# A change to a kernel

A Trainium2 kernel in raw Bass for eight cores. Each change is traced through the code before it is run; then its result is given, and at the end why.

## The inputs

From the reference program:

~~~python
kernel_name = 'mk_xattn_ffn_d2_seqx_r8_0dd54a'
~~~

The reference program's inputs, by name, type and shape, before any split over the cores:

~~~text
x: float32 [8, 256, 256]
ctx_2048: float32 [8, 64, 256]
L0_xattn_ln_w: float32 [256]
L0_xattn_ln_b: float32 [256]
L0_xattn_wq: float32 [2048, 256]
L0_xattn_wq_scale: float32 []
L0_xattn_q_in_scale: float32 [256]
L0_xattn_wqx: float32 [2048, 256]
L0_xattn_wqx_scale: float32 []
L0_xattn_qx_in_scale: float32 [256]
L0_xattn_wk: float32 [1024, 256]
L0_xattn_wk_scale: float32 []
L0_xattn_k_in_scale: float32 [256]
L0_xattn_wv: float32 [1024, 256]
L0_xattn_wv_scale: float32 []
L0_xattn_v_in_scale: float32 [256]
L0_xattn_w_kv_x: float32 [2048, 256]
L0_xattn_qln_w: float32 [128]
L0_xattn_qln_b: float32 [128]
L0_xattn_kln_w: float32 [128]
L0_xattn_kln_b: float32 [128]
L0_xattn_qxln_w: float32 [128]
L0_xattn_qxln_b: float32 [128]
L0_xattn_kxln_w: float32 [128]
L0_xattn_kxln_b: float32 [128]
L0_xattn_wproj: float32 [256, 4096]
L0_xattn_proj_w_scale: float32 []
L0_xattn_proj_in_scale: float32 []
L0_xattn_proj_smooth: float32 [4096]
L0_ffn_expert_bias: float32 [8]
L0_ffn_gate_w: float32 [8, 256]
L0_ffn_w1: float32 [8, 128, 256]
L0_ffn_w2: float32 [8, 256, 128]
L0_ffn_w3: float32 [8, 128, 256]
L0_ffn_sw1: float32 [128, 256]
L0_ffn_sw2: float32 [256, 128]
L0_ffn_sw3: float32 [128, 256]
L1_xattn_wq: float32 [256, 256]
L1_xattn_bq: float32 [256]
L1_xattn_wkv: float32 [512, 256]
L1_xattn_bkv: float32 [512]
L1_xattn_wp: float32 [256, 256]
L1_xattn_bp: float32 [256]
L1_ffn_select_weight: float32 [8, 256, 8]
L1_ffn_select_mean_diff: float32 [8, 256]
L1_ffn_imp_center: float32 [8]
L1_ffn_imp_slope: float32 [8]
L1_ffn_lora_update: float32 [8, 256, 8]
L1_ffn_lora_degen: float32 [8, 256, 8]
L1_ffn_bias_w: float32 [8, 256]
L1_ffn_debias_w: float32 [8, 256]
~~~

## The kernel

This version passes the check below. Parts that the changes do not touch are left out, as marked.

~~~python
import concourse.bass as bass
from concourse import mybir
from contextlib import ExitStack
import numpy as np
F32 = mybir.dt.float32
F32R = mybir.dt.float32r
BF16 = mybir.dt.bfloat16
F16 = mybir.dt.float16
U16 = mybir.dt.uint16
U32 = mybir.dt.uint32
ALU = mybir.AluOpType
ACT = mybir.ActivationFunctionType
AX = mybir.AxisListType
CORES = 8
B, S, SC, D, HD = 1, 256, 64, 256, 128
G, NH = 8, 16
KT = D // 128
TT = S // 128
NG = G * HD
EPS = 1e-5
FP8_MAX = 448.0
HEAD_SCALE = 1.0 / float(np.sqrt(HD))
Q_IN, QX_IN, K_IN, V_IN = range(4)
FP8_SHIFT = 2.0 ** 8
FP8_TOP = FP8_MAX / FP8_SHIFT
FP8_TIES = 1.5 * 2.0 ** 30
class Ticks:
    def __init__(self, engine, semaphore):
        self.engine, self.semaphore, self.count = engine, semaphore, 0
    def tick(self, instruction):
        self.count += 1
        return instruction.then_inc(self.semaphore, 1)
    def settle(self):
        self.engine.wait_ge(self.semaphore, self.count)
def wait(engine, semaphore, value):
    if value > 0:
        engine.wait_ge(semaphore, value)
def keep_busy(nc, bank, ident, products):
    for _ in range(products):
        nc.tensor.matmul(bank[:, 0:128], ident[:], ident[:], start=True, stop=True)
def spread(column, shape):
    return column.unsqueeze(2).to_broadcast(shape)
class Programs:
    def __init__(self, sync, gpsimd, scalar, vector, tensor):
# ... lines 45 to 51 stand in the diff
    PER_CHUNK = CHUNK // HD
    W_OUT_AFTER = 5
    w_out = sb("w_out", [128, 2 * NH, D], BF16)
    ctxT = sb("ctxT", [128, KT, 2, SC])
    vec = sb("vec", [128, 8])
    vin = sb("vin", [128, KT, 6])
    sca = sb("sca", [128, 6])
    inv_smooth = sb("inv_smooth", [128, 2 * NH])
    inv_in = sb("inv_in", [128, 4, KT])
    in_scale = sb("in_scale", [128, 4, KT])
    in_affine = sb("in_affine", [128, 4, KT, 2])
    out_scale = sb("out_scale", [128, 1])
    q_affine = sb("q_affine", [128, 2, 2])
    exp_warm = sb("exp_warm", [128, 1])
    stats = sb("x_stats", [128, TT, 6])
    mv = sb("x_mv", [128, TT, 2])
    rstd = sb("x_rstd", [128, TT])
    xs_hi, xs_lo = xs_parts[:, 0], xs_parts[:, 1]
    k_rstd = sb("k_rstd", [128, TT, G])
    k_shift = sb("k_shift", [128, G])
    kx_var = sb("kx_var", [SC, G])
    kx_rstd = sb("kx_rstd", [SC, G])
    kx_shift = sb("kx_shift", [SC, G])
    kxT = sb("kxT", [128, G, SC])
    vx = sb("vx", [2 * SC, NG])
    q_stats = sb("q_stats", [128, TT, 4, 3])
    q_var = sb("q_var", [128, TT, 4])
    q_rstd = sb("q_rstd", [128, TT, 4])
    q_shift = sb("q_shift", [128, 4])
    p = sb("p", [128, 2, TT, S])
    px = sb("px", [128, 2, TT, SC])
    top = sb("top", [128, 2, TT, 2])
    total = sb("total", [128, 2, TT, 2])
    pT = sb("pT", [128, 2, TT, S])
# ... lines 86 to 92 stand in the diff
    kT = kT.rearrange("p (g s) -> p g s", g=G)
    v = v.rearrange("p (t n) -> p t n", t=TT)
    qT = qT.rearrange("p (a b s) -> p a b s", a=2, b=2)
    w_kv = early_sb("w_kv", [128, KT, 2, NG], F32R)
    w_kvx = early_sb("w_kvx", [128, KT, 2 * NG])
    z = early_sb("z", [128, TT, D])
    y_in = early_sb("y_in", [128, 4, KT * S], BF16)
    clipped_in = early_sb("clipped_in", [128, 2, KT * S], F16)
    xq = early_sb("xq", [128, 2, KT, S], F16)
    k_stats = early_sb("k_stats", [128, TT, G, 3])
    k_var = early_sb("k_var", [128, TT, G])
    k_norm = early_sb("k_norm", [128, TT, NG])
    kx_stats = early_sb("kx_stats", [SC, G, 3])
    kx_norm = early_sb("kx_norm", [SC, NG])
    ps_q, ps_s = ps[:, 0:2], ps[:, 2:4]
    ps_pxT = ps[:, 4, 0:128]
    ps_pT = ps[:, 5].rearrange("p (k s) -> p k s", k=TT)
    ps_o = [ps[:, b].rearrange("p (i s) -> p i s", i=2) for b in (*[6] * (NH - 1), 2)]
    ps_out = ps[:, 7].rearrange("p (t d) -> p t d", t=TT)
    ps_zT = ps[:, 7].rearrange("p (k s) -> p k s", k=KT)
    def semaphores(names):
        return [sem("a0_" + name) for name in names.split()]
    (params_in, ctx_in, w_vx_in, w_k_in, w_v_in, w_out_in, x_in, consts_ready, scales_ready,
     exp_warmed, blocks_zeroed) = semaphores(
        "params_in ctx_in w_vx_in w_k_in w_v_in w_out_in x_in consts_ready scales_ready exp_warmed blocks_zeroed")
    w_q_in = [sem(f"a0_w_q{g}_in") for g in range(G)]
    (x_var_ready, x_rstd_ready, z_ready, zT_done, affine_ready, y_in_ready, xq_ready, xs_hi_ready,
     xs_ready) = semaphores("x_var_ready x_rstd_ready z_ready zT_done affine_ready y_in_ready xq_ready xs_hi_ready "
                            "xs_ready")
    (k_done, k_var_ready, k_rstd_ready, k_shift_ready, k_norm0_ready, k_norm1_ready, kT_done, kT0_ready, kT1_ready,
     v0_ready, v1_ready) = semaphores("k_done k_var_ready k_rstd_ready k_shift_ready k_norm0_ready "
                                              "k_norm1_ready kT_done kT0_ready kT1_ready v0_ready v1_ready")
    (kx_done, kx_var_ready, kx_rstd_ready, kx_shift_ready, kx_norm_ready, kxT_done, kxT_ready, vx_done,
     vx_ready) = semaphores("kx_done kx_var_ready kx_rstd_ready kx_shift_ready kx_norm_ready kxT_done kxT_ready "
# ... lines 127 to 134 stand in the diff
    def scored(step):
        return {-2: 0, -1: -1}.get(step, step + 1)
    def group_at(step, ahead):
        g, odd = divmod(step + ahead, 2)
        return g if not odd and 0 <= g < G else None
    def sync(sp):
        sp.dma_start(x[:], P["x"][0].rearrange("(t p) d -> p t d", p=128)).then_inc(x_in, 16)
        for dst, src in ((vin[:], P["vin"].rearrange("(t p) n -> p t n", p=128)),
                         (sca[:], P["sca"].partition_broadcast(128)), (vec[:], P["vec"]),
                         (inv_smooth[:], P["smooth"])):
            sp.dma_start(dst, src).then_inc(params_in, 16)
        for copy in range(2):
            sp.dma_start(ctxT[:, :, copy], P["ctxT"].rearrange("(t p) n -> p t n", p=128)).then_inc(ctx_in, 16)
        for half in range(2):
            cols = slice(half * NG, (half + 1) * NG)
            sp.dma_start(w_kvx[:, :, cols], P["w_kvx"].rearrange("(t p) n -> p t n", p=128)[:, :, cols]
                         ).then_inc((ctx_in, w_vx_in)[half], 16)
    def gpsimd(pool, beside):
        pool_ticks = Ticks(pool, pool_order)
        tick, settle = pool_ticks.tick, pool_ticks.settle
        def keys_in(which, loaded):
            nc.gpsimd.dma_start(w_kv[:, :, which], P["w_kv"][which].rearrange("(t p) n -> p t n", p=128)
                                ).then_inc(loaded, 16)
        def queries_in(g):
            nc.gpsimd.dma_start(w_q[:, g].rearrange("p t n -> p (t n)"), P["w_q"][g]).then_inc(w_q_in[g], 16)
        def output_in():
            nc.gpsimd.dma_start(w_out[:].rearrange("p c n -> p (c n)"), P["w_out"]).then_inc(w_out_in, 16)
        def power(var, out, var_ready, value, ready):
            pool.wait_ge(var_ready, value)
            rows, columns = out.shape
            nc.gpsimd.tensor_tensor(out, var, minus_half[0:rows, 0:columns], ALU.pow).then_inc(ready, 1)
        def queries_power(g):
            wait(pool, q_norm0_ready, g)
            power(q_var[:].rearrange("p t j -> p (t j)"), q_rstd[:].rearrange("p t j -> p (t j)"),
                  q_var_ready, g + 1, q_rstd_ready)
        def queries_normalised(g):
            pool.wait_ge(q_shift_ready, g + 1)
            wait(pool, qT_done, 2 * g)
            for j in range(4):
                cols = slice(j * HD, (j + 1) * HD)
                last = nc.gpsimd.tensor_scalar(q_norm[:, 0, cols], q_raw[:, g % 2, 0, cols], q_rstd[:, 0, j:j + 1],
                                               q_shift[:, j:j + 1], ALU.mult, ALU.add)
            last.then_inc(q_norm0_ready, 1)
        nc.gpsimd.memset(minus_half[:], -0.5).then_inc(consts_ready, 1)
        tick(nc.gpsimd.memset(ident[:], 0.0))
        keys_in(0, w_k_in)
        settle()
        nc.gpsimd.affine_select(out=ident[:], in_=ident[:], compare_op=ALU.not_equal, fill=1.0, base=0,
                                pattern=[[-1, 128]], channel_multiplier=1).then_inc(consts_ready, 1)
        queries_in(0)
        pool.wait_ge(consts_ready, 2)
        nc.gpsimd.memset(pxT[:], 0.0).then_inc(blocks_zeroed, 1)
        for i in range(2):
            power(mv[:, :, 1], rstd[:], x_var_ready, i + 1, x_rstd_ready)
        queries_in(1)
        keys_in(1, w_v_in)
        for g in range(2, W_OUT_AFTER):
            queries_in(g)
        output_in()
        for g in range(W_OUT_AFTER, G):
            queries_in(g)
        power(kx_var[:], kx_rstd[:], kx_var_ready, 1, kx_rstd_ready)
        for t in range(TT):
            power(k_var[:, t], k_rstd[:, t], k_var_ready, t + 1, k_rstd_ready)
        for n in STEPS:
            if (g := group_at(n, 4)) is not None:
                queries_power(g)
            if (g := group_at(n, 4)) is not None:
                queries_normalised(g)
            beside(n)
    def scalar(act, beside):
        def input_scaled(i):
            for kt in range(KT):
                last = nc.scalar.activation(y_in[:, i, kt * S:(kt + 1) * S], ps_zT[:, kt, :], ACT.Identity,
                                            scale=in_affine[:, KINDS[i], kt, 0:1], bias=in_affine[:, KINDS[i], kt, 1:2])
            last.then_inc(y_in_ready, 1)
        def input_high(i):
            act.wait_ge(xq_ready, i + 1)
            for kt in range(KT):
                last = nc.scalar.activation(xs_hi[:, KINDS[i], kt, :], xq[:, i % 2, kt, :], ACT.Copy,
# ... lines 215 to 247 left out
        def queries_raw(g):
            for t in range(TT):
                act.wait_ge(q_done, TT * g + t + 1)
                wait(act, (q_norm0_ready, q_norm1_ready)[t], g - 1)
                nc.scalar.activation(q_raw[:, g % 2, t, :], ps_q[:, t, :], ACT.Copy).then_inc(q_raw_ready, 1)
        def queries_out(g):
            for kind in range(2):
                act.wait_ge(qT_done, 2 * g + kind + 1)
                wait(act, scores_done, TT * (2 * g - 2))
                nc.scalar.activation(qT[:, g % 2, kind, :], ps_q[:, kind, :], ACT.Identity,
                                     scale=q_affine[:, kind, 0:1], bias=q_affine[:, kind, 1:2]).then_inc(qT_ready, 1)
        def exponentials(i):
            s = i % 2
            wait(act, pT_done, i - 1)
            for t in range(TT):
                act.wait_ge(top_ready, TT * i + t + 1)
                nc.scalar.activation(p[:, s, t], ps_s[:, t, 0:S], ACT.Exp, bias=top[:, s, t, 0:1],
                                     accum_out=total[:, s, t, 0:1])
                nc.scalar.activation(px[:, s, t], ps_s[:, t, S:S + SC], ACT.Exp, bias=top[:, s, t, 1:2],
                                     accum_out=total[:, s, t, 1:2]).then_inc(exp_ready, 1)
        def probabilities_out(i):
            act.wait_ge(pT_done, i + 1)
            wait(act, pv_done, i - 1)
# ... lines 271 to 274 left out
            last.then_inc(pT_ready, 1)
        def over_smooth(i):
            act.wait_ge(pv_done, i + 1)
            wait(act, cat_ready, i - 1)
            for part in range(2):
                c = part * NH + i
                last = nc.scalar.activation(y[:, i % 2, part * S:(part + 1) * S], ps_o[i][:, part, :], ACT.Copy,
                                            scale=inv_smooth[:, c:c + 1])
            last.then_inc(y_ready, 1)
# ... lines 284 to 295 left out
        for n in STEPS:
# ... lines 297 to 314 left out
            if head(scored(n)):
                exponentials(scored(n))
            if n == NH - 1:
                probabilities_out(n)
            if head(n - 1):
                over_smooth(n - 1)
            if head(n) and n < NH - 1:
                probabilities_out(n)
            beside(n)
    def vector(dve, beside):
        ticks = Ticks(dve, dve_order)
        tick, settle = ticks.tick, ticks.settle
        def input_parameters():
# ... lines 328 to 332 left out
            for i, kind in enumerate(KINDS):
# ... lines 334 to 364 left out
        def fp8_rounded(values, clipped, out):
            tick(nc.vector.tensor_scalar(clipped, values, FP8_TOP, -FP8_TOP, ALU.min, ALU.max))
            settle()
            return nc.vector.tensor_scalar(out.bitcast(U16), clipped.bitcast(U16), FP8_TIES, FP8_TIES, ALU.add,
                                           ALU.subtract)
        def input_rounded(i):
            dve.wait_ge(y_in_ready, i + 1)
            wait(dve, xs_ready, i - 1)
            fp8_rounded(y_in[:, i], clipped_in[:, i % 2], xq[:, i % 2].rearrange("p k s -> p (k s)")
# ... lines 374 to 376 left out
            for kt in range(KT):
                last = nc.vector.scalar_tensor_tensor(
                    out=xs_lo[:, KINDS[i], kt, :], in0=xq[:, i % 2, kt, :], scalar=in_scale[:, KINDS[i], kt:kt + 1],
                    in1=xs_hi[:, KINDS[i], kt, :].bitcast(F32), op0=ALU.mult, op1=ALU.subtract)
            last.then_inc(xs_ready, 1)
        def pair_statistics(stats, src):
            tick(nc.vector.bn_stats(stats.rearrange("p a n -> p (a n)"), src.rearrange("p (a f) -> p f a", a=2)))
        def variances(var, stats, ready):
            settle()
            nc.vector.tensor_scalar(var, stats, 1.0 / HD, EPS, ALU.mult, ALU.add).then_inc(ready, 1)
        def key_statistics(t):
            for g in range(0, G, 2):
                c, col = 2 * t + g // PER_CHUNK, g % PER_CHUNK * HD
                dve.wait_ge(k_done, c + 1)
                pair_statistics(k_stats[:, t, g:g + 2], ps[:, K_BANKS[c], col:col + 2 * HD])
            variances(k_var[:, t], k_stats[:, t, :, 2], k_var_ready)
        def key_shifts():
            dve.wait_ge(k_rstd_ready, 1)
            nc.vector.scalar_tensor_tensor(out=k_shift[:], in0=k_stats[:, 0, :, 1], scalar=-1.0, in1=k_rstd[:, 0],
                                           op0=ALU.mult, op1=ALU.mult).then_inc(k_shift_ready, 1)
        def keys_normalised():
            dve.wait_ge(k_rstd_ready, TT)
            for g in range(G):
                bank, col = K_BANKS[2 + g // PER_CHUNK], g % PER_CHUNK * HD
                last = nc.vector.tensor_scalar(k_norm[:, 1, g * HD:(g + 1) * HD], ps[:, bank, col:col + HD],
                                               k_stats[:, 1, g, 1:2], k_rstd[:, 1, g:g + 1], ALU.subtract, ALU.mult)
            last.then_inc(k_norm1_ready, 1)
        def keys_out(c):
            dve.wait_ge(kT_done, c - 2 + 1)
            nc.vector.tensor_scalar(kT[:, 2 * c:2 * c + 2].rearrange("p g s -> p (g s)"), ps[:, K_BANKS[c]],
                                    vec[:, 2:3], vec[:, 3:4], ALU.mult, ALU.add).then_inc(kT1_ready, 1)
        def values_out(c):
            dve.wait_ge(v_done, c + 1)
            nc.vector.tensor_copy(v[:, 1, (c - 2) * CHUNK:(c - 1) * CHUNK], ps[:, V_BANKS[c]]).then_inc(v1_ready, 1)
        def context_statistics():
            dve.wait_ge(kx_done, 1)
            for g in range(0, G, 2):
                bank, col = CK_BANKS[g // PER_CHUNK], g % PER_CHUNK * HD
                pair_statistics(kx_stats[:, g:g + 2], ps[0:SC, bank, col:col + 2 * HD])
            variances(kx_var[:], kx_stats[:, :, 2], kx_var_ready)
        def context_shifts():
            dve.wait_ge(kx_rstd_ready, 1)
            nc.vector.scalar_tensor_tensor(out=kx_shift[:], in0=kx_stats[:, :, 1], scalar=-1.0, in1=kx_rstd[:],
                                           op0=ALU.mult, op1=ALU.mult).then_inc(kx_shift_ready, 1)
        def query_statistics(g):
            for t in range(TT):
                dve.wait_ge(q_raw_ready, TT * g + t + 1)
                wait(dve, q_norm1_ready, g)
                for j in range(0, 4, 2):
                    pair_statistics(q_stats[:, t, j:j + 2], q_raw[:, g % 2, t, j * HD:(j + 2) * HD])
        def query_variances():
            variances(q_var[:], q_stats[:, :, :, 2], q_var_ready)
        def query_shifts(g):
            dve.wait_ge(q_rstd_ready, g + 1)
            wait(dve, q_norm0_ready, g)
            nc.vector.scalar_tensor_tensor(out=q_shift[:], in0=q_stats[:, 0, :, 1], scalar=-1.0, in1=q_rstd[:, 0, :],
                                           op0=ALU.mult, op1=ALU.mult).then_inc(q_shift_ready, 1)
        def queries_normalised(g):
            wait(dve, qT_done, 2 * g)
            for j in range(4):
                cols = slice(j * HD, (j + 1) * HD)
                last = nc.vector.tensor_scalar(q_norm[:, 1, cols], q_raw[:, g % 2, 1, cols], q_stats[:, 1, j, 1:2],
                                               q_rstd[:, 1, j:j + 1], ALU.subtract, ALU.mult)
            last.then_inc(q_norm1_ready, 1)
        def tops(i):
            s = i % 2
            for t in range(TT):
                dve.wait_ge(scores_done, TT * i + t + 1)
                nc.vector.tensor_reduce(top[:, s, t, 0:1], ps_s[:, t, 0:S], AX.X, ALU.max, negate=True)
                nc.vector.tensor_reduce(top[:, s, t, 1:2], ps_s[:, t, S:S + SC], AX.X, ALU.max, negate=True
                                        ).then_inc(top_ready, 1)
        def probabilities(i):
            s = i % 2
            for t in range(TT):
                dve.wait_ge(exp_ready, TT * i + t + 1)
                tick(nc.vector.reciprocal(total[:, s, t], total[:, s, t]))
                settle()
                nc.vector.tensor_scalar(p[:, s, t], p[:, s, t], total[:, s, t, 0:1], None, ALU.mult)
                nc.vector.tensor_scalar(px[:, s, t], px[:, s, t], total[:, s, t, 1:2], None, ALU.mult
                                        ).then_inc(p_ready, 1)
# ... lines 457 to 466 stand in the diff
        statistics(x)
        normalised(0, x)
        statistics(z)
        dve.wait_ge(params_in, 64)
        input_parameters()
        normalised(1, z)
        parameters()
        input_rounded(0)
        input_rounded(1)
        input_low(0)
        input_low(1)
        input_rounded(2)
        context_statistics()
        key_statistics(0)
        input_low(2)
        input_rounded(3)
        context_shifts()
        key_statistics(1)
        key_shifts()
        keys_normalised()
        for n in STEPS:
            if head(scored(n)):
                tops(scored(n))
            if (g := group_at(n, 4)) is not None and g != 1:
                query_variances()
            if n == -4:
                input_low(3)
                keys_out(2)
            if n == -1:
                for c in range(2, 2 * TT):
                    values_out(c)
            if head(n - 2):
                output_rounded(n - 2)
            if (g := group_at(n, 5)) is not None:
                query_statistics(g)
            if n == -3:
                query_variances()
            if n == -2:
                query_shifts(1)
                queries_normalised(1)
            if head(scored(n)):
                probabilities(scored(n))
            if (g := group_at(n, 4)) is not None and g != 1:
                query_shifts(g)
                queries_normalised(g)
            if n == -4:
                keys_out(3)
            beside(n)
        return result
    def tensor(pe, beside):
        def rows_transposed():
            pe.wait_ge(consts_ready, 2)
            keep_busy(nc, ps[:, 0], ident, 18)
            pe.wait_ge(z_ready, 1)
            for t in range(TT):
                for kt in range(KT):
                    last = nc.tensor.transpose(ps_zT[:, kt, t * 128:(t + 1) * 128], z[:, t, kt * 128:(kt + 1) * 128],
                                               ident[:])
            last.then_inc(zT_done, 1)
        def linear(out, kind, t, w, done):
            rows = slice(t * 128, (t + 1) * 128)
            for kt in range(KT):
                for n, part in enumerate((xs_hi, xs_lo)):
                    last = nc.tensor.matmul(out, part[:, kind, kt, rows], w[:, kt], start=kt + n == 0,
                                            stop=kt + n == KT)
            if done:
                last.then_inc(done, 1)
        def context_linear(bank, copies, first):
            for kt in range(KT):
                last = nc.tensor.matmul(ps[0:copies * SC, bank], ctxT[:, kt, 0:copies].rearrange("p a s -> p (a s)"),
                                        w_kvx[:, kt, first:first + CHUNK], start=kt == 0, stop=kt == KT - 1)
            return last
        def context_keys():
            pe.wait_ge(ctx_in, 48)
            for c in range(2):
                last = context_linear(CK_BANKS[c], 1, c * CHUNK)
            last.then_inc(kx_done, 1)
        def context_values(c):
            pe.wait_ge((kx_norm_ready, kxT_ready)[c], 1)
            pe.wait_ge(w_vx_in, 16)
            context_linear(CV_BANKS[c], 2, NG + c * CHUNK).then_inc(vx_done, 1)
        def context_keys_transposed():
            pe.wait_ge(kx_norm_ready, 1)
            for g in range(G):
                last = nc.tensor.transpose(ps[:, CK_BANKS[0], g * SC:(g + 1) * SC], kx_norm[:, g * HD:(g + 1) * HD],
                                           ident[0:SC, 0:SC])
# ... lines 553 to 555 left out
            pe.wait_ge(xs_ready, KINDS.index(K_IN) + 1)
            pe.wait_ge(y_in_ready, len(KINDS))
            for c in range(2 * TT):
                t, half = divmod(c, 2)
                linear(ps[:, K_BANKS[c]], K_IN, t, w_kv[:, :, 0, half * CHUNK:(half + 1) * CHUNK], k_done)
        def keys_transposed():
            pe.wait_ge(k_norm0_ready, 1)
            pe.wait_ge(k_norm1_ready, 1)
            for c in (2, 3, 0, 1):
                for gg in range(2):
                    for t in range(TT):
                        g = 2 * c + gg
                        last = nc.tensor.transpose(ps[:, K_BANKS[c], gg * S + t * 128:gg * S + (t + 1) * 128],
                                                   k_norm[:, t, g * HD:(g + 1) * HD], ident[:])
                last.then_inc(kT_done, 1)
        def values(t):
            pe.wait_ge(w_v_in, 16)
            pe.wait_ge(xs_ready, KINDS.index(V_IN) + 1)
            for half in range(2):
                c = 2 * t + half
                pe.wait_ge((kT1_ready, v0_ready)[t], half + 1)
                linear(ps[:, V_BANKS[c]], V_IN, t, w_kv[:, :, 1, half * CHUNK:(half + 1) * CHUNK], v_done)
        def queries(g):
            pe.wait_ge(w_q_in[g], 16)
            wait(pe, q_raw_ready, TT * g)
            wait(pe, qT_ready, 2 * g - 2)
            places = [(n, t) for t in range(TT) for n in range(2)]
            for n, t in places if g else sorted(places):
                kind, cols = (Q_IN, QX_IN)[n], slice(n * 2 * HD, (n + 1) * 2 * HD)
                pe.wait_ge(xs_ready, KINDS.index(kind) + 1)
                linear(ps_q[:, t, cols], kind, t, w_q[:, g, :, cols], q_done if n else None)
        def queries_transposed(g):
            pe.wait_ge(q_norm0_ready, g + 1)
            pe.wait_ge(q_norm1_ready, g + 1)
            if g + 1 < G:
                pe.wait_ge(q_raw_ready, TT * (g + 2))
            for kind in range(2):
                for h in range(2):
                    for t in range(TT):
                        col = (2 * kind + h) * HD
                        last = nc.tensor.transpose(ps_q[:, kind, h * S + t * 128:h * S + (t + 1) * 128],
                                                   q_norm[:, t, col:col + HD], ident[:])
                last.then_inc(qT_done, 1)
        def scores(i):
            g, s = divmod(i, 2)
            pe.wait_ge(qT_ready, 2 * g + 2)
            if i == 0:
                for ready in (kT0_ready, kT1_ready):
                    pe.wait_ge(ready, 2)
                pe.wait_ge(kxT_ready, 1)
            for t in range(TT):
                wait(pe, exp_ready, TT * (i - 1) + t + 1 if i else 0)
                rows = slice(s * S + t * 128, s * S + (t + 1) * 128)
                nc.tensor.matmul(ps_s[:, t, 0:S], qT[:, g % 2, 0, rows], kT[:, g, :], start=True, stop=True)
                nc.tensor.matmul(ps_s[:, t, S:S + SC], qT[:, g % 2, 1, rows], kxT[:, g, :], start=True, stop=True
                                 ).then_inc(scores_done, 1)
        def probabilities_transposed(i):
            s = i % 2
            wait(pe, pT_ready, i)
            if i == 0:
                pe.wait_ge(vx_ready, 2)
            for t in range(TT):
                pe.wait_ge(p_ready, TT * i + t + 1)
                rows = slice(t * 128, (t + 1) * 128)
                for k in range(TT):
                    nc.tensor.transpose(ps_pT[:, k, rows], p[:, s, t, k * 128:(k + 1) * 128], ident[:])
            nc.tensor.transpose(ps_pxT, px[:, s].rearrange("p t s -> p (t s)"), ident[:]).then_inc(pT_done, 1)
        def values_weighted(i):
            g, s = divmod(i, 2)
            cols = slice(g * HD, (g + 1) * HD)
            pe.wait_ge(pT_ready, i + 1)
            if i < NH - 1:
                wait(pe, y_ready, i)
            if i == 0:
                for ready in (v0_ready, v1_ready):
                    pe.wait_ge(ready, 2)
            for k in range(TT):
                nc.tensor.matmul(ps_o[i][:, 0, :], v[:, k, cols], pT[:, s, k, :], start=k == 0, stop=k == TT - 1)
            nc.tensor.matmul(ps_o[i][:, 1, :], vx[:, cols], pxT[:, s, :], start=True, stop=True).then_inc(pv_done, 1)
        def projected(i):
# ... lines 636 to 647 stand in the diff
        keys()
        keep_busy(nc, ps[:, 0], ident, 8)
        for n in STEPS:
            if n == -5:
                context_keys_transposed()
                context_values(0)
                queries(1)
                keys_transposed()
                context_values(1)
            if n == -4:
                queries_transposed(0)
                values(0)
            if n == -1:
                values(1)
            if head(scored(n)):
                scores(scored(n))
            if n == NH - 1:
                probabilities_transposed(n)
                values_weighted(n - 1)
                values_weighted(n)
            else:
                if head(n - 1) and n < NH:
# ... lines 670 to 679 stand in the diff
                queries(g)
            beside(n)
    return Programs(sync=sync, gpsimd=gpsimd, scalar=scalar, vector=vector, tensor=tensor)
def row_tile_layers(nc, sem, sb, ps, P, work, w_q, xs_parts, x1, x1_ready, ident, minus_half, freed, freed_at,
                    queries_done, queries_done_at, queries_left, queries_left_at, out, out_stored):
    E, HID = 8, 128
    NE = E + 1
    UNITS = TT * NE
    ORDER = (E, *range(E))
    UP_BANKS, HT_BANK, SUM_BANKS, SCORE_BANKS, CHAIN_BANKS = (1, 2, 5), 3, (4, 0), ((6, 5), (1, 2)), (7, 0)
    H, DH = 16, 16
    OT = D // 128
    HPT = H // OT
    PAIRS = H // 2
    HALF = D // OT * SC // DH
    INT_MAX, LEAST, NEAREST = 127.0, 1e-8, 1.5 * 2.0 ** 23
    SOFT_SCALE = 1.0 / float(np.sqrt(DH))
    N, SEL, RANK = 8, 8, 8
    NS, NR = N * SEL, N * RANK
    COLS = NS + N + NR
    BACK = NR + N
    TURN_BANKS, DOT_BANK = (3, 5), 4
    WT_BANKS, SCALES_BANK, KK_BANK, VV_BANK = (0, 1), 7, 5, 6
    WHOLE_STEPS, DIAGONAL_STEP, OWN_STEP, TRANSPOSE_STEP, COPY_STEP = (5, 6), 7, 8, NH - 2, NH
    p, pT = (work[:, i * TT * H * SC:(i + 1) * TT * H * SC] for i in range(2))
    p = p.rearrange("p (t n) -> p t n", t=TT)
    pT = pT.rearrange("p (t j s) -> p t j s", t=TT, j=PAIRS)
    z, x2, centered, rows, twice, kept, x2_biased, scaled, zT, rowsT = (
        work[:, 2 * TT * H * SC + i * TT * D:2 * TT * H * SC + (i + 1) * TT * D] for i in range(10))
    z, x2, centered, rows, twice, kept, x2_biased, scaled = (
        w.rearrange("p (t d) -> p t d", t=TT)
        for w in (z, x2, centered, rows, twice, kept, x2_biased, scaled))
    zT = zT.rearrange("p (t k s) -> p t k s", t=TT, k=KT)
    rowsT = rowsT.rearrange("p (t k s) -> p t k s", t=TT, k=KT)
    spare = [w_q[:, i // KT, i % KT] for i in range(KT * G)] + [
        xs_parts[:, 0, i].rearrange("p k s -> p (k s)") for i in range(2)]
    up_high, up_low = ([spare[i].rearrange("p (k n) -> p k n", k=KT) for i in range(first, first + NE)]
                       for first in (0, NE))
    zT_high, zT_low = (xs_parts[:, 1, i].rearrange("p k s -> p (k s)").rearrange("p (t k s) -> p t k s", t=TT, k=KT)
                       for i in range(2))
    up = sb("up", [128, KT, NE, 2 * HID])
    down = sb("down", [HID, NE, D])
    gate_w = sb("gate_w", [128, KT, E])
    gate_b = sb("gate_b", [128, E])
    number = sb("number", [128, E])
    stats = sb("stats", [128, TT, 6])
    mv = sb("mv", [128, 3, TT, 2])
    rstd = sb("rstd", [128, 3, TT])
    score = sb("score", [128, TT, E])
    choice = sb("choice", [128, TT, E])
    best = sb("best", [128, TT, 8])
    best_at = sb("best_at", [128, TT, 8], U32)
    best_no = sb("best_no", [128, TT, 2])
    chosen = sb("chosen", [128, TT, E])
    half = sb("half", [128, TT, NE])
    half_sq = sb("half_sq", [128, TT, NE])
    th = sb("th", [128, 2, HID])
    gated = sb("gated", [128, 2, HID])
    h = sb("h", [128, 2, HID])
    hT = sb("hT", [HID, 2, 128])
    w_raw = sb("w_raw", [128, 2, OT, D])
    w_amax = sb("w_amax", [128, 2, OT])
    w_scale = sb("w_scale", [128, 2, OT])
    w_inv = sb("w_inv", [128, 2, OT])
    wT = sb("wT", [128, 2, KT, D], BF16)
    w_kv = sb("w_kv", [128, KT, 2 * D])
    ctx2T = sb("ctx2T", [128, KT, 2, SC])
    ones = sb("ones", [128, 128])
    minus_nearest = sb("minus_nearest", [128, 1])
    diag = sb("diag", [128, 2, OT, 128])
    wp_scale = sb("wp_scale", [128, D])
    bp_rows = sb("bp_rows", [128, D])
    bv_rows = sb("bv_rows", [128, D])
    bq = sb("bq", [1, D])
    bq_over = sb("bq_over", [1, D])
    bk = sb("bk", [128, OT])
    keysT = sb("keysT", [128, OT, SC])
    key_mask = sb("key_mask", [128, HPT])
    k_blocks = sb("k_blocks", [128, OT, HPT, SC])
    values = sb("values", [128, D])
# ... lines 760 to 793 left out
    chosenT = sb("chosenT", [BACK, S])
    def semaphores(prefix, names):
        return [sem(prefix + name) for name in names.split()]
    (moe_in, a1_in, f1_in, consts_ready, masks_made, w_whole_ready, diag_ready, own_ready, kk_done, kk_ready, vv_done,
     wT_done, wT_ready, scales_done, wp_scale_ready, bq_over_ready, k_blocks_ready, v_blocks_ready,
     late_order) = semaphores(
        "late_", "moe_in a1_in f1_in consts_ready masks_made w_whole_ready diag_ready own_ready kk_done kk_ready vv_done "
        "wT_done wT_ready scales_done wp_scale_ready bq_over_ready k_blocks_ready v_blocks_ready order")
    (m_var_ready, m_rstd_ready, z_ready, zT_done, zT_ready, logits_done, m_exp_ready, chosen_ready, up_high_ready,
     up_low_ready, zT_high_ready, zT_low_ready, up_done, th_ready,
     h_ready, hT_done, hT_ready, down_done, x2_ready) = semaphores(
        "m_", "var_ready rstd_ready z_ready zT_done zT_ready logits_done exp_ready chosen_ready up_high_ready "
        "up_low_ready zT_high_ready zT_low_ready up_done th_ready "
        "h_ready hT_done hT_ready down_done x2_ready")
    (a_var_ready, a_rstd_ready, whole_ready, wholeT_done, xT_ready, q_done, qT_ready, scores_done, shifted_ready,
     a_exp_ready, pT_done, pT_ready, o_done, o_whole_ready, oT_done, oqT_ready, out_done, biased_ready,
     x3_ready) = semaphores(
        "a1_", "var_ready rstd_ready whole_ready wholeT_done xT_ready q_done qT_ready scores_done shifted_ready "
        "exp_ready pT_done pT_ready o_done o_whole_ready oT_done oqT_ready out_done biased_ready x3_ready")
    (f_var_ready, f_rstd_ready, rows_ready, rowsT_done, rowsT_ready, zz_ready, dots_done, norm_ready, sq_ready,
     arg_ready, f_exp_ready, f_chosen_ready, cT_done, cT_ready, back_done, twice_ready, result_ready) = semaphores(
        "f1_", "var_ready rstd_ready rows_ready rowsT_done rowsT_ready zz_ready dots_done norm_ready sq_ready arg_ready "
        "exp_ready chosen_ready cT_done cT_ready back_done twice_ready result_ready")
# ... lines 817 to 916 left out
    def scalar(act):
# ... lines 918 to 945 left out
        def gate(u):
            t, e, s = unit(u)
            act.wait_ge(up_done, u + 1)
            wait(act, chosen_ready, t + (u % NE > 0))
            wait(act, h_ready, u - 1)
            nc.scalar.activation(th[:, s], ps[:, up_bank(u), 0:HID], ACT.Tanh, scale=half[:, t, e:e + 1]
                                 ).then_inc(th_ready, 1)
        def hidden_out(u):
            act.wait_ge(hT_done, u + 1)
            wait(act, down_done, u - 1)
# ... lines 956 to 968 left out
        def exponentials(t, ot):
            act.wait_ge(shifted_ready, OT * t + ot + 1)
            part = p[:, t, ot * HALF:(ot + 1) * HALF]
            nc.scalar.activation(part, part, ACT.Exp, scale=x_soft[:, t:t + 1]).then_inc(a_exp_ready, 1)
        def probabilities_out(t, ot):
            act.wait_ge(pT_done, OT * t + ot + 1)
            half = slice(ot * (PAIRS // OT), (ot + 1) * (PAIRS // OT))
            nc.scalar.activation(pT[:, t, half].rearrange("p j s -> p (j s)"), bank(SCORE_BANKS[t][ot]), ACT.Copy
                                 ).then_inc(pT_ready, 1)
# ... lines 978 to 993 left out
        def chosen_out():
            act.wait_ge(cT_done, 1)
            nc.scalar.activation(chosenT[:], ps[0:BACK, TURN_BANKS[0], 0:S], ACT.Copy).then_inc(cT_ready, 1)
# ... lines 997 to 1038 left out
    def vector(dve):
# ... lines 1040 to 1054 left out
        def scale_diagonals():
            for ot in range(OT):
                nc.vector.tensor_scalar(diag[:, 0, ot], ident[:], w_inv[:, 0, ot:ot + 1], None, ALU.mult)
                last = nc.vector.tensor_scalar(diag[:, 1, ot], ident[:], w_scale[:, 1, ot:ot + 1], None, ALU.mult)
# ... lines 1059 to 1138 left out
        def hidden(u):
# ... lines 1140 to 1144 left out
            wait(dve, hT_done, u - 1)
# ... lines 1146 to 1171 left out
        def shifted(t, ot):
            dve.wait_ge(scores_done, OT * t + ot + 1)
# ... lines 1174 to 1196 left out
        def output_scaled(t):
            dve.wait_ge(out_done, t + 1)
# ... lines 1199 to 1324 left out
    def tensor(pe):
        def keep_warm(number, products):
            keep_busy(nc, bank(number), ident, products)
        def tile_transposed(out, src, done):
            for kt in range(KT):
                last = nc.tensor.transpose(out[:, kt * 128:(kt + 1) * 128], src[:, kt * 128:(kt + 1) * 128], ident[:])
# ... lines 1331 to 1343 left out
        def weights_transposed(w):
            pe.wait_ge(w_whole_ready, w + 1)
            for ot in range(OT):
                for kt in range(KT):
                    at = kt * D + ot * 128
                    last = nc.tensor.transpose(ps[:, WT_BANKS[w], at:at + 128],
                                               w_raw[:, w, ot, kt * 128:(kt + 1) * 128], ident[:])
# ... lines 1351 to 1370 left out
        def expert_up(u):
# ... lines 1372 to 1376 left out
            wait(pe, h_ready, u - len(UP_BANKS) + 1)
# ... lines 1378 to 1380 left out
            for kt in range(KT):
                for n, (rows_part, up_part) in enumerate(parts):
# ... lines 1383 to 1385 left out
        def hidden_transposed(u):
            pe.wait_ge(h_ready, u + 1)
            wait(pe, hT_ready, u)
            nc.tensor.transpose(ps[:, HT_BANK, 0:128], h[:, u % 2], ident[:]).then_inc(hT_done, 1)
# ... lines 1390 to 1396 left out
        def whole_transposed(t):
# ... lines 1398 to 1400 left out
            nc.tensor.transpose(chain[0:1, D:D + 128], x_inv[:, t:t + 1], ident[:])
# ... lines 1402 to 1412 left out
        def scores(t, ot):
# ... lines 1414 to 1416 left out
            nc.tensor.matmul(bank(SCORE_BANKS[t][ot]), qT[:, t, ot], k_blocks[:, ot].rearrange("p h s -> p (h s)"),
                             start=True, stop=True).then_inc(scores_done, 1)
        def probabilities_transposed(t, ot):
            pe.wait_ge(a_exp_ready, OT * t + ot + 1)
            for j in range(PAIRS // OT):
                at = ot * HALF + j * 128
                last = nc.tensor.transpose(ps[:, SCORE_BANKS[t][ot], j * 128:(j + 1) * 128], p[:, t, at:at + 128],
                                           ident[:])
            last.then_inc(pT_done, 1)
        def values_weighted(t, ot):
            pe.wait_ge(pT_ready, OT * t + ot + 1)
# ... lines 1428 to 1435 left out
        def projected(t):
            pe.wait_ge(oqT_ready, t + 1)
            for kt in range(KT):
                last = nc.tensor.matmul(ps[:, CHAIN_BANKS[t], 0:D], oqT[:, t, kt], wT[:, 1, kt], start=kt == 0,
                                        stop=kt == KT - 1)
            last.then_inc(out_done, 1)
        def own_products_summed():
            pe.wait_ge(x2_ready, 1)
            pe.wait_ge(own_ready, 1)
            for t in range(TT):
                for kt in range(KT):
                    nc.tensor.matmul(products[:, t], ones[:], w_own[:, kt], start=t + kt == 0, stop=False,
                                     skip_group_check=True)
# ... lines 1449 to 1451 left out
        def adapter_dots(t):
            pe.wait_ge(rowsT_ready, t + 1)
            for kt in range(KT):
                last = nc.tensor.matmul(products[:, t], rowsT[:, t, kt], w_f[:, kt], start=False,
                                        stop=t == TT - 1 and kt == KT - 1, skip_group_check=True)
            last.then_inc(dots_done, 1)
        def chosen_transposed():
            pe.wait_ge(f_chosen_ready, 1)
            for t in range(TT):
                last = nc.tensor.transpose(ps[0:BACK, TURN_BANKS[0], t * 128:(t + 1) * 128], f_chosen[:, t], ident[:])
# ... lines 1462 to 1473 left out
        def layers():
# ... lines 1475 to 1521 left out
            projected(0)
            keep_warm(TURN_BANKS[0], 4)
            output_transposed(1)
            projected(1)
# ... lines 1526 to 1536 left out
def megakernel(nc, P, out):
    sem = nc.alloc_semaphore
    out_stored = sem("out_stored")
    with nc.cleanup_on_exit(), ExitStack() as kept:
# ... lines 1541 to 1543 left out
        ident = kept_sb("ident", [128, 128])
        minus_half = kept_sb("minus_half", [128, TT * G])
        work = kept_sb("work", [128, 3 * G * S + 3 * TT * 4 * HD])
        ps = kept.enter_context(nc.psum_tensor("ps", [128, 8, 512], F32))
        w_q = kept_sb("w_q", [128, G, KT, 4 * HD], F32R)
        xs_parts = kept_sb("xs_parts", [128, 2, 4, KT, S], F32R)
        x1_ready, v_done, q_done, qT_ready = (
            sem(name) for name in ("x1_ready", "a0_v_done", "a0_q_done", "a0_qT_ready"))
        with ExitStack() as early:
            def sb(name, shape, dt=F32):
                return kept.enter_context(nc.sbuf_tensor("a0_" + name, shape, dt))
            def early_sb(name, shape, dt=F32):
                return early.enter_context(nc.sbuf_tensor("a0_" + name, shape, dt))
            attention0 = attention_layer0(nc, sem, sb, early_sb, ps, P, work, w_q, xs_parts, x, x1, x1_ready, ident,
# ... lines 1558 to 1560 left out
        late = row_tile_layers(nc, sem, late_sb, ps, P, work, w_q, xs_parts, x1, x1_ready, ident, minus_half, v_done,
# ... lines 1562 to 1587 left out
def kernel(**inputs):
# ... lines 1589 to 1601 left out
    laid = {
# ... lines 1603 to 1605 left out
        "w_out": by_partitions(a0("wproj").T).reshape(128, -1),
# ... lines 1607 to 1635 left out
    out = nc.dram_tensor("out", (B, S, D), F32, kind="ExternalOutput").ap()
# ... lines 1637 to 1639 left out
~~~

## The check

Each version is built for the chip and then run in the instruction-level simulator with its race detector on. The run must end, and the outputs must be finite and agree with the reference within bounds. A version can fail by a data race, a semaphore race, a deadlock, NaN or inf, wrong values, a read of memory that it has not written, or a refusal by the build. The simulator fills memory that was never written with NaN and refuses most reads of bytes that still belong to an earlier tile. The race detector takes semaphore waits and drains, with what follows from them, as order. Queue order serves between TensorE's matmuls and transposes, except in the row-tile case below; on another engine it does not order a compute instruction's write after an earlier compute instruction's read, whatever the distance. It also counts as data races, when nothing orders them, two engines on one PSUM bank and 32-partition quadrant, reads included; two matmuls from different row tiles of one tiling mode into one bank and quadrant; and two Pool instructions in which different Q7 cores both read or both write the same 16 partitions, the cores being counted from each operand's start partition. A wait on an engine's compute instruction covers its earlier compute instructions. Most reads of SBUF or PSUM bytes last written under another tensor's name are refused, padding included.

## Change 1, to the kernel above

~~~diff
--- before.py
+++ after.py
@@ -45,7 +45,8 @@
         self.sync, self.gpsimd, self.scalar, self.vector, self.tensor = sync, gpsimd, scalar, vector, tensor
 def attention_layer0(nc, sem, sb, early_sb, ps, P, work, w_q, xs_parts, x, x1, x1_ready, ident, minus_half,
                      v_done, q_done, qT_ready):
-    STEPS = range(-6, NH + 4)
+    PROJECTED_LATER, CAT_SLOTS = 3, 4
+    STEPS = range(-6, NH + PROJECTED_LATER)
     KINDS = (K_IN, Q_IN, QX_IN, V_IN)
     K_BANKS, V_BANKS, CK_BANKS, CV_BANKS = (2, 3, 6, 7), (6, 7, 6, 7), (4, 5), (5, 4)
     CHUNK = 512
@@ -86,7 +87,7 @@
     pxT = sb("pxT", [TT * SC, 2, S])
     y = sb("y", [128, 2, 2 * S], BF16)
     clipped = sb("clipped", [128, 2, 2 * S], F16)
-    cat = sb("cat", [128, 2, 2, S], F16)
+    cat = sb("cat", [128, CAT_SLOTS, 2, S], F16)
     kT, v, qT = (work[:, i * G * S:(i + 1) * G * S] for i in range(3))
     q_work = work[:, 3 * G * S:3 * G * S + 3 * TT * 4 * HD].rearrange("p (a t n) -> p a t n", a=3, t=TT)
     q_raw, q_norm = q_work[:, 0:2], q_work[:, 2]
@@ -127,8 +128,9 @@
                             "vx_done vx_ready")
     (q_raw_ready, q_var_ready, q_rstd_ready, q_shift_ready, q_norm0_ready, q_norm1_ready, qT_done) = semaphores(
         "q_raw_ready q_var_ready q_rstd_ready q_shift_ready q_norm0_ready q_norm1_ready qT_done")
-    (scores_done, top_ready, exp_ready, p_ready, pT_done, pT_ready, pv_done, y_ready, cat_ready,
-     out_done) = semaphores("scores_done top_ready exp_ready p_ready pT_done pT_ready pv_done y_ready cat_ready out_done")
+    (scores_done, top_ready, exp_ready, p_ready, pT_done, pT_ready, pv_done, y_ready, cat_ready, out_done,
+     rows_out_done) = semaphores("scores_done top_ready exp_ready p_ready pT_done pT_ready pv_done y_ready cat_ready "
+                                 "out_done rows_out_done")
     dve_order, pool_order = semaphores("dve_order pool_order")
     def head(i):
         return 0 <= i < NH
@@ -457,10 +459,11 @@
         def output_rounded(i):
             s = i % 2
             dve.wait_ge(y_ready, i + 1)
-            wait(dve, out_done, i - 1)
-            fp8_rounded(y[:, s], clipped[:, s], cat[:, s].rearrange("p i s -> p (i s)")).then_inc(cat_ready, 1)
+            wait(dve, out_done, i - CAT_SLOTS + 1)
+            fp8_rounded(y[:, s], clipped[:, s], cat[:, i % CAT_SLOTS].rearrange("p i s -> p (i s)")
+                        ).then_inc(cat_ready, 1)
         def result(t):
-            dve.wait_ge(out_done, NH)
+            dve.wait_ge(rows_out_done, t + 1)
             nc.vector.scalar_tensor_tensor(out=x1[:, t], in0=ps_out[:, t], scalar=out_scale[:, 0:1], in1=x[:, t],
                                            op0=ALU.mult, op1=ALU.add).then_inc(x1_ready, 1)
         dve.wait_ge(x_in, 16)
@@ -636,12 +639,17 @@
             pe.wait_ge(cat_ready, i + 1)
             if i == 0:
                 pe.wait_ge(w_out_in, 16)
-            for part in range(2):
-                for t in range(TT):
-                    last = nc.tensor.matmul(ps_out[:, t, :], cat[:, i % 2, part, t * 128:(t + 1) * 128],
-                                            w_out[:, part * NH + i, :], start=i + part + t == 0,
-                                            stop=i == NH - 1 and part == 1, skip_group_check=True)
-            last.then_inc(out_done, 1)
+            places = [(part, t) for part in range(2) for t in range(TT)]
+            if i == NH - 1:
+                places = [(part, t) for t in range(TT) for part in range(2)]
+            for n, (part, t) in enumerate(places):
+                last = nc.tensor.matmul(ps_out[:, t, :], cat[:, i % CAT_SLOTS, part, t * 128:(t + 1) * 128],
+                                        w_out[:, part * NH + i, :], start=i + n == 0,
+                                        stop=i == NH - 1 and part == 1, skip_group_check=True)
+                if i == NH - 1 and part == 1:
+                    last.then_inc(rows_out_done, 1)
+            if i < NH - 1:
+                last.then_inc(out_done, 1)
         rows_transposed()
         context_keys()
         keep_busy(nc, ps[:, 0], ident, 6)
@@ -670,10 +678,10 @@
                     values_weighted(n - 1)
                 if head(n):
                     probabilities_transposed(n)
-            if n - 4 == NH - 2:
-                keep_busy(nc, ps_s[:, 1], ident, 11)
-            if head(n - 4):
-                projected(n - 4)
+            if n - PROJECTED_LATER == NH - 1:
+                keep_busy(nc, ps_s[:, 1], ident, 8)
+            if head(n - PROJECTED_LATER):
+                projected(n - PROJECTED_LATER)
             if g := group_at(n, 3):
                 queries_transposed(g)
             if (g := group_at(n, 6)) is not None and g != 1:
~~~

### Trace

**Step 1. The hunks in order.**
- Constants: `PROJECTED_LATER, CAT_SLOTS = 3, 4`. `STEPS` becomes -6..18 where it was -6..19.
- `cat` grows from 2 to 4 slots of `[2, S]` F16.
- A new semaphore `rows_out_done` is allocated.
- `output_rounded` now waits `out_done` at `i - CAT_SLOTS + 1` and writes slot `i % 4`.
- `result(t)` waits `rows_out_done` at `t + 1` instead of `out_done` at `NH`.
- `projected` reorders the last head by row tile, increments `rows_out_done` at each tile's last product, and increments `out_done` only for heads 0..14.
- The step loop of `tensor` runs `projected(n - 3)`, with 8 filler products before the last head instead of 11 before the head preceding it.

**Step 2. Step range.** Does the shorter range drop work? The last `projected` is head 15 at n = 18, which is the last value of the range. `output_rounded(15)` runs at n = 17 and `over_smooth(15)` at n = 16. The largest printed late step is `COPY_STEP = NH`, 16. Nothing printed needs n = 19. The `beside` bodies are left out.

**Step 3. Slots of `cat`.** The writer is VectorE at `cat[:, i % CAT_SLOTS]`; the reader is TensorE at the same index.
- i = 0..3: the thresholds are -3, -2, -1, 0. `wait` skips them all, and slots 0..3 are fresh.
- i = 4: slot 0, `out_done >= 1`, which is projected(0), the previous reader of slot 0.
- i = 9: slot 1, `out_done >= 6`, which is projected(5).
- i = 15: slot 3, `out_done >= 12`, which is projected(11).

`out_done` now ends at 15, above the largest printed wait of 12. The read side is held by `pe.wait_ge(cat_ready, i + 1)`. Each reuse is ordered by a completion increment.

**Step 4. `clipped` and `y` keep two slots.** Could the weaker `out_done` wait uncover a reuse of `clipped[:, s]`? Head i writes the slot that head i - 2's second instruction reads, and that instruction increments `cat_ready` to i - 1. `over_smooth(i)` has `wait(act, cat_ready, i - 1)` before it raises `y_ready` to i + 1, and VectorE waits for `y_ready >= i + 1`. The read of `clipped` therefore completes first, through ScalarE. For i = 2 this is `cat_ready >= 1` and `y_ready >= 3`. The same wait protects `y`.

**Step 5. Progress with the earlier projection.** At TensorE step n, `projected(n - 3)` needs `cat_ready >= n - 2`, made by VectorE at its step n - 1. That call needs `y_ready >= n - 2`, made by ScalarE at its step n - 2. Ahead of it in VectorE step n - 1, `tops(n)` needs scores(n), issued in TensorE step n - 1.
- n = 3: `projected(0)` needs `output_rounded(0)` at VectorE step 2, behind `tops(3)`, from scores(3) at TensorE step 2.
- n = 10: `projected(7)` needs VectorE step 9.
- n = 18: `projected(15)` needs VectorE step 17, which holds only the rounding among the printed calls.

In the other direction, VectorE step i + 2 needs `projected(i - 4)`, from TensorE step i - 1. No cycle appears.

**Step 6. Filler products.** `keep_busy(nc, ps_s[:, 1], ident, 8)` runs at n = 18 and writes bank 3. Its last readers are `exponentials(15)` and `tops(15)`. TensorE already waited `p_ready` for head 15 in `probabilities_transposed(15)` at n = 15; `probabilities` follows `exp_ready`, which follows `top_ready`. Both readers finished. Step n = 18 is also where the old filler ran, since n - 4 = 14 there.

**Step 7. Accumulation flags.** `start=i + n == 0` is true only for head 0's first product, place (0, 0), as before. That product clears bank 7's written bits. Place (0, 1) then overwrites its own columns, and everything later adds. The Trainium skill's page "PSUM — Partial Sum Buffer" says that matmuls without the first flag overwrite where the bit is clear and add where it is set. The reorder for head 15 only permutes additions to disjoint column ranges against each other, not within a range. Values stay right if the accesses are ordered.

**Step 8. The last head against `result`.** For i = 15 the order is (0, t0), (1, t0), (0, t1), (1, t1). `rows_out_done` becomes 1 at the second product and 2 at the fourth.

On VectorE, `result(0)` does `dve.wait_ge(rows_out_done, 1)` and then reads `in0=ps_out[:, 0]`. Is anything still accessing that bank? `ps_out = ps[:, 7].rearrange("p (t d) -> p t d", t=TT)` puts both row tiles in bank 7: columns 0..255 for t = 0 and 256..511 for t = 1, that is 1 KiB each of one 2 KiB bank. Both occupy all 128 partitions, so all four quadrants.

Products three and four write `ps_out[:, 1]` in bank 7 after the increment that frees `result(0)`. No semaphore stands between those two writes and the VectorE read: value 1 covers products one and two and earlier ones only. TensorE does not wait on VectorE between products two and three.

The columns are disjoint, but that does not help. The PSUM page says that a TensorE write and a VectorE read on one bank and quadrant collide even at disjoint columns, and that the guard must be by bank and quadrant. The check counts two engines on one bank and quadrant as a data race. The old wait, `out_done >= NH`, followed all four products.

**Step 9. Could the caller of `result` order it otherwise?** The call lies in left-out lines. An extra wait there would have to follow product four, which signals only `rows_out_done = 2`, or later TensorE work. Nothing printed shows such a wait, and the per-tile threshold `t + 1` carries the ordering by itself. `result(1)` waits for 2 and is safe.

**Step 10. Remaining items.** `cat` grows from 2048 to 4096 bytes per partition; the total cannot be formed. The operand dtypes are unchanged, and `rows_out_done` is raised by one engine only.

**Step 11. Forecast.** The slot, progress and flag questions close. The fault left is VectorE's read of bank 7 in `result(0)`, unordered with TensorE's last two writes to the same bank and quadrants. The forecast is a data race reported as a PSUM bank conflict. The residual doubt is the unseen call site of `result`.

Verdict before the run: it fails with a data race (chance of passing: 4 in 100).

### Result

The version failed with a data race.

~~~text
PsumBankConflict: PSUM bank conflict (core 0): DVE READ(ps) and the earlier PE WRITE(ps) both use PSUM bank 7, partitions 0-31, and nothing orders them: the earlier instruction is PE instruction #564 and engine DVE is only synchronized with PE instructions through #562.
Prior Instruction I-2592 :  PE Matmult out=[dt.float32@ps_set+3840:[[4096, 128], [1, 256]]] in=[dt.bfloat16@a0_w_out_set+7936:[[8192, 128], [1, 256]], dt.float16@a0_cat_set+1920:[[2048, 128], [1, 128]]] start_tensor_calc=False stop_tensor_calc=True tile_size=(128, 128) tile_position=(0, 0)  update:S[a0_rows_out_done]++1
Current Instruction I-1472 : DVE TensorScalarPtr wait:S[a0_rows_out_done]>=1 out=[dt.float32@x1_set:[[512, 128], [1, 256]]] in=[dt.float32@ps_set+3584:[[4096, 128], [1, 256]], dt.float32@a0_out_scale_set:[[1, 128], [1, 1]], dt.float32@x_set:[[512, 128], [1, 256]]] op0=AluOpType.mult reverse0=False op1=AluOpType.add reverse1=False apply_transpose=False is_tensor_scalar_addr=False is_scalar_tensor_tensor=True is_tensor_tensor_scan=False negate_second_output=False  update:S[x1_ready]++1
~~~

## Trying a fix

Step 8 found this. PE #564 is its fourth product: ps+3840 is bank 7, `t` 1, and its own update makes `rows_out_done` 2. DVE reads ps+3584 after value 1, which covers PE only through #562, product two. The read needs value `TT`.

~~~diff
--- before.py
+++ after.py
@@ -464,5 +464,5 @@
                         ).then_inc(cat_ready, 1)
         def result(t):
-            dve.wait_ge(rows_out_done, t + 1)
+            dve.wait_ge(rows_out_done, TT)
             nc.vector.scalar_tensor_tensor(out=x1[:, t], in0=ps_out[:, t], scalar=out_scale[:, 0:1], in1=x[:, t],
                                            op0=ALU.mult, op1=ALU.add).then_inc(x1_ready, 1)
~~~

Value 2 comes only with the fourth product, so both calls of `result` read bank 7 after every write of `projected`. Two increments are made, so the wait can be met. The four slots, the earlier projection and the reordered last head stay. No space is added. The remaining risk is a fault that the first one hid, in left-out lines that counted on step 19 or on the old timing of bank 7. Chance of passing: 91 in 100.

The patched version passed the check.

The run confirms that one changed wait clears the conflict and that nothing else in the patched version fails the check; it was not run on a chip. The patch cures the fault with no more order than one shared bank needs. It gives up the early read of row tile 0. The reorder of `places` now serves no printed wait, and the increment after head 15's second product only helps to make up the count of 2. No other printed place needs mending.

## Why change 1 failed

The rule that decides the case is the one of step 8: two engines on one bank and quadrant need order even at disjoint columns. Before the change, `dve.wait_ge(out_done, NH)` held both reads, since count 16 came only with the last product of head 15.

A run of the failing version on a chip could be harmed. The PSUM page reports `PSUM_COLLISION`, status 1004 and wrong read data when such accesses overlap; not run here.

The trace in hindsight. Step 8 decided it, and it holds.

Recounted, these hold too: the `out_done` thresholds 1, 6 and 12, the final count 15, the projection at n = 18, and 2048 to 4096 bytes for `cat`.

Step 9 rested on the left-out call of `result`; the message settles it, since it shows VectorE ordered only through the second product. Steps 2, 5 and 6 rest partly on the left-out `beside` bodies. The patched version keeps the four `cat` slots, the earlier projection and the filler, so its pass closes steps 2 to 6 for the check. No second fault showed.

To carry over. When a change splits one completion signal into per-tile signals so that VectorE or ScalarE can read or write a PSUM tile early, check whether TensorE's remaining writes fall in the same bank and quadrants, not just in the same columns.
